# A change to a kernel

A Trainium2 kernel in Tile for eight cores. Each change is traced through the code before it is run; then its result is given, and at the end why.

## The inputs

From the reference program:

~~~python
kernel_name = 'mk_adj_seq_d1_adj_r2_a7f8b7'
~~~

The reference program's inputs, by name, type and shape, before any split over the cores:

~~~text
x: bfloat16 [8, 1024, 256]
adj: bfloat16 [8, 1024, 1024]
L0_gnn_Wq: bfloat16 [256, 256]
L0_gnn_bq: bfloat16 [256]
L0_gnn_Wk: bfloat16 [256, 256]
L0_gnn_bk: bfloat16 [256]
L0_gnn_Wv: bfloat16 [256, 256]
L0_gnn_bv: bfloat16 [256]
L0_gnn_Wo: bfloat16 [256, 256]
L0_gnn_bo: bfloat16 [256]
L0_gnn_gamma: bfloat16 [256]
L0_gnn_beta: bfloat16 [256]
~~~

## The kernel

This version passes the check below.

~~~python
import math
import concourse.bass as bass
from concourse import mybir
from concourse.libnrt import ArmIdentity, PhysicalAddress, get_dma_mask_from_physical
from concourse.masks import make_identity
BF = mybir.dt.bfloat16
F32 = mybir.dt.float32
AF = mybir.ActivationFunctionType
OP = mybir.AluOpType
N, D, H, DK = 1024, 256, 8, 32
NT = N // 128
CH = [(0, 2), (2, 2), (4, 2), (6, 1), (7, 1)]
SCALE = 1.0 / math.sqrt(DK)
LOGICAL = [ArmIdentity(k, n=128).logical for k in range(128)]
def input_shard_spec():
    b = ("core_a", "core_b", "hbm")
    return {"x": (b, None, None), "adj": (b, None, None)}
def kernel(tc, ins, outs):
    nc = tc.nc
    x, adj, out = ins["x"][:, :, :], ins["adj"][:, :, :], outs[0][:, :, :]
    W = {k: ins["L0_gnn_W" + k][:, :] for k in "qkvo"}
    B = {k: ins["L0_gnn_b" + k][:] for k in "qkvo"}
    with (
        tc.tile_pool(name="const", bufs=1) as cp,
        tc.tile_pool(name="work", bufs=4) as wp,
        tc.tile_pool(name="small", bufs=3) as sp,
        tc.tile_pool(name="ps_s", bufs=3, space=bass.MemoryType.PSUM) as ps_s,
        tc.tile_pool(name="ps_o", bufs=1, space=bass.MemoryType.PSUM) as ps_o,
        tc.tile_pool(name="ps_m", bufs=1, space=bass.MemoryType.PSUM) as ps_m,
    ):
        ident = cp.tile([128, 128], BF, name="ident")
        make_identity(nc, ident[:])
        xr = x[0].rearrange("(p t) d -> p t d", t=NT)
        ar = adj[0].rearrange("(p t) k -> p t k", t=NT)
        xs = [cp.tile([128, 2, D], BF, name=f"xs{i}") for i in range(4)]
        wn = {k: cp.tile([128, 2, D], BF, name=f"wn_{k}") for k in "qkvo"}
        adjn = [cp.tile([128, nt, N], BF, name=f"adjn{c}") for c, (_, nt) in enumerate(CH)]
        b8 = cp.tile([6, 128], BF, name="b8")
        bo = cp.tile([1, D], BF, name="bo")
        gb = cp.tile([128, 2, D], BF, name="gb")
        def load_x(eng, i):
            eng.dma_start(xs[i][:], xr[:, 2 * i : 2 * i + 2, :])
        def load_w(eng, k):
            eng.dma_start(wn[k][:], W[k].rearrange("(a p) d -> p a d", p=128))
        def load_adj(eng, c):
            t0, nt = CH[c]
            eng.dma_start(adjn[c][:], ar[:, t0 : t0 + nt, :])
        load_x(nc.sync, 0)
        load_w(nc.scalar, "k")
        load_w(nc.sync, "q")
        nc.scalar.dma_start(b8[0:2, :], B["q"].rearrange("(g p) -> g p", p=128))
        nc.scalar.dma_start(b8[2:4, :], B["k"].rearrange("(g p) -> g p", p=128))
        load_x(nc.sync, 1)
        load_adj(nc.sync, 0)
        load_w(nc.scalar, "v")
        load_x(nc.sync, 2)
        load_x(nc.sync, 3)
        load_adj(nc.sync, 1)
        nc.gpsimd.dma_start(b8[4:6, :], B["v"].rearrange("(g p) -> g p", p=128))
        load_w(nc.sync, "o")
        nc.gpsimd.dma_start(bo[:], B["o"].unsqueeze(0))
        nc.gpsimd.dma_start(gb[:, 0, :], ins["L0_gnn_gamma"][:].unsqueeze(0).to_broadcast([128, D]))
        nc.gpsimd.dma_start(gb[:, 1, :], ins["L0_gnn_beta"][:].unsqueeze(0).to_broadcast([128, D]))
        for c in range(2, len(CH)):
            load_adj(nc.sync, c)
        one = cp.tile([128, 128], BF, name="one")
        nc.vector.memset(one[:], 1.0)
        mhalf = cp.tile([128, 2], F32, name="mhalf")
        nc.vector.memset(mhalf[:], -0.5)
        warm = sp.tile([128, 1], F32, name="warm")
        nc.scalar.activation(warm[:], mhalf[:, 0:1], AF.Exp)
        wT = {k: cp.tile([128, 2, D], BF, name=f"wT_{k}") for k in "qkvo"}
        xT = [cp.tile([128, 2, 256], BF, name=f"xT{i}") for i in range(4)]
        qT = [cp.tile([128, 2, nt * 128], BF, name=f"qT{c}") for c, (_, nt) in enumerate(CH)]
        kT = [cp.tile([128, 2, 256], BF, name=f"kT{i}") for i in range(4)]
        v_sb = [cp.tile([128, 2, H, DK + 1], BF, name=f"v{i}") for i in range(4)]
        for i in range(4):
            nc.vector.memset(v_sb[i][:, :, :, DK : DK + 1], 1.0)
        adjT = [cp.tile([128, NT, nt, 128], BF, name=f"adjT{c}") for c, (_, nt) in enumerate(CH)]
        bT = cp.tile([128, 6], F32, name="bT")
        bvT = cp.tile([128, 2], BF, name="bvT")
        brow = cp.tile([1, D], BF, name="brow")
        def ps(pool, shape, dt):
            return (
                ps_s.tile(shape, dt, name="s_ps", tag="s") if pool == "s" else ps_m.tile(shape, dt, name="m_ps", tag="m")
            )
        def evict(eng, dst, src, bias=None):
            if eng is nc.scalar:
                if bias is None:
                    nc.scalar.copy(dst, src)
                else:
                    nc.scalar.activation(dst, src, AF.Identity, bias=bias)
            elif bias is None:
                nc.vector.tensor_copy(dst, src)
            else:
                nc.vector.tensor_scalar(dst, src, bias, None, op0=OP.add)
        def w_part(k, gs, pool, eng):
            pt = ps(pool, [128, 2, D], BF)
            for a in range(2):
                for g in gs:
                    nc.tensor.transpose(
                        pt[:, a, g * 128 : (g + 1) * 128], wn[k][:, g, a * 128 : (a + 1) * 128], ident[:]
                    )
            sl = slice(gs[0] * 128, (gs[-1] + 1) * 128)
            evict(eng, wT[k][:, :, sl], pt[:, :, sl])
        def x_part(i, pool, eng):
            pt = ps(pool, [128, 2, 256], BF)
            for a in range(2):
                for j in range(2):
                    nc.tensor.transpose(
                        pt[:, a, j * 128 : (j + 1) * 128], xs[i][:, j, a * 128 : (a + 1) * 128], ident[:]
                    )
            evict(eng, xT[i][:], pt[:])
        def bias_part(pool):
            pt = ps(pool, [128, 6], BF)
            nc.tensor.transpose(pt[:, 0:4], b8[0:4, :], ident[0:4, 0:4])
            nc.vector.tensor_copy(bT[:, 0:4], pt[:, 0:4])
        def proj(dst, k, g, i, sl, pool, eng):
            n = sl.stop - sl.start
            pp = ps(pool, [128, n], F32)
            for a in range(2):
                nc.tensor.matmul(
                    pp[:], wT[k][:, a, g * 128 : (g + 1) * 128], xT[i][:, a, sl], start=(a == 0), stop=(a == 1)
                )
            col = (0 if k == "q" else 2) + g
            evict(eng, dst, pp[:], bias=bT[:, col : col + 1])
        def k_part(i, g, pool, eng):
            proj(kT[i][:, g, :], "k", g, i, slice(0, 256), pool, eng)
        def q_part(c, g, pool, eng):
            t0, nt = CH[c]
            o = (t0 % 2) * 128
            proj(qT[c][:, g, :], "q", g, t0 // 2, slice(o, o + nt * 128), pool, eng)
        def v_part(i, pool, eng):
            pv_ = ps(pool, [128, 2, D], F32)
            for j in range(2):
                for a in range(2):
                    nc.tensor.matmul(
                        pv_[:, j, :], xT[i][:, a, j * 128 : (j + 1) * 128], wT["v"][:, a, :],
                        start=(a == 0), stop=(a == 1),
                    )
            evict(eng, v_sb[i][:, :, :, 0:DK], pv_[:].rearrange("p t (h d) -> p t h d", h=H))
        def brow_part(pool):
            pt = ps(pool, [128, 6], BF)
            nc.tensor.transpose(pt[:, 0:6], b8[:], ident[0:6, 0:6])
            nc.vector.tensor_copy(bvT[:], pt[:, 4:6])
            pb = ps(pool, [1, D], F32)
            for a in range(2):
                nc.tensor.matmul(pb[:], bvT[:, a : a + 1], wT["o"][:, a, :], start=(a == 0), stop=False)
            nc.tensor.matmul(pb[:], one[0:1, 0:1], bo[:], start=False, stop=True)
            nc.vector.tensor_copy(brow[:], pb[:])
        def adj_part(c, hf, pool):
            nt = CH[c][1]
            nj = 8 // nt
            pt = ps(pool, [128, nj, nt, 128], BF)
            src = adjn[c][:].rearrange("p t (k j) -> p t j k", j=NT)
            for j in range(nj):
                for t in range(nt):
                    nc.tensor.transpose(pt[:, j, t, :], src[:, t, hf * nj + j, :], ident[:])
            nc.vector.tensor_scalar(adjT[c][:, hf * nj : hf * nj + nj, :, :], pt[:], 1e-8, None, op0=OP.max)
        onat = [cp.tile([128, nt, 2, 128], BF, name=f"onat{c}") for c, (_, nt) in enumerate(CH)]
        oT = [cp.tile([128, 2, nt * 128], BF, name=f"oT{c}") for c, (_, nt) in enumerate(CH)]
        ysb = [cp.tile([128, nt, D], BF, name=f"ysb{c}") for c, (_, nt) in enumerate(CH)]
        recv = [cp.tile([128, 8, nt * D], BF, name=f"recv{c}") for c, (_, nt) in enumerate(CH)]
        outv = out.rearrange("r (p t) d -> p r t d", t=NT)
        def tail(c):
            t0, nt = CH[c]
            last = c == len(CH) - 1
            py = ps("m", [128, nt, D], F32)
            for t in range(nt):
                tt = t0 + t
                nc.tensor.matmul(py[:, t, :], ident[:], xs[tt // 2][:, tt % 2, :], start=True, stop=False)
                nc.tensor.matmul(py[:, t, :], one[0:1, :], brow[:], start=False, stop=False)
                for g in range(2):
                    nc.tensor.matmul(
                        py[:, t, :], oT[c][:, g, t * 128 : (t + 1) * 128], wT["o"][:, g, :],
                        start=False, stop=(g == 1),
                    )
            st = sp.tile([128, nt, 6], F32, name="st")
            mv = sp.tile([128, nt, 2], F32, name="mv")
            rs = sp.tile([128, nt], F32, name="rs")
            for t in range(nt):
                nc.vector.bn_stats(st[:, t, :], py[:, t, :])
                nc.vector.bn_aggr(mv[:, t, :], st[:, t, :])
            nc.vector.tensor_scalar(rs[:], mv[:, :, 1], 1e-5, None, op0=OP.add)
            nc.gpsimd.tensor_tensor(rs[:], rs[:], mhalf[:, 0:nt], op=OP.pow)
            z = sp.tile([128, nt, D], BF, name="z")
            for t in range(nt):
                nc.vector.tensor_scalar(
                    z[:, t, :], py[:, t, :], mv[:, t, 0:1], rs[:, t : t + 1], op0=OP.subtract, op1=OP.mult
                )
            eng = nc.vector if last else nc.gpsimd
            eng.tensor_tensor(z[:], z[:], gb[:, 0:1, :].to_broadcast([128, nt, D]), op=OP.mult)
            eng.tensor_tensor(ysb[c][:], z[:], gb[:, 1:2, :].to_broadcast([128, nt, D]), op=OP.add)
        with tc.collective(
            replica_groups=[list(range(8))], shared_outs=[r[:] for r in recv], sems=len(CH)
        ) as cc:
            def exchange(c):
                t0, nt = CH[c]
                for arm in tc.SwitchCoreId([mybir.EngineType.Pool, mybir.EngineType.SP], n=128):
                    me = arm.logical % 8
                    base = int(arm) // 8 * 8
                    zero = next(PhysicalAddress.from_phys(k) for k in range(base, base + 8) if LOGICAL[k] % 8 == 0)
                    if me:
                        cc.remote_dma(
                            recv[c][:, me, :],
                            ysb[c][:].rearrange("p t d -> p (t d)"),
                            remote_sem=cc.sems[c],
                            pid=zero.pnc,
                            routing_id=zero.rid,
                            dma_engine_mask=get_dma_mask_from_physical(arm.pa.phys, zero.phys),
                        )
                    else:
                        total = sum(
                            bin(get_dma_mask_from_physical(k, zero.phys)).count("1")
                            for k in range(base, base + 8)
                            if k != zero.phys
                        )
                        if c == 0:
                            cc.wait_entry_barrier(synchronizes=[recv[0][:]])
                        cc.wait_inc(cc.sems[c], total, acquire=[recv[c][:]])
                        nc.sync.dma_start(outv[:, 0, t0 : t0 + nt, :], ysb[c][:])
                        nc.sync.dma_start(
                            outv[:, 1:8, t0 : t0 + nt, :],
                            recv[c][:, 1:8, :].rearrange("p r (t d) -> p r t d", t=nt),
                        )
            bats = []
            for c, (t0, nt) in enumerate(CH):
                for g in range(2):
                    nb = 2 * nt
                    bats += [(c, g, i, nb) for i in range(nb)]
            sps, pms, ops = {}, {}, {}
            def score(b):
                c, g, i, nb = bats[b]
                nt = CH[c][1]
                nk = NT // nb
                s = [ps_s.tile([128, 2, nk, nt * 128], F32, name="s_ps", tag="s") for _ in range(2)]
                for k2 in range(nk):
                    kt = i * nk + k2
                    for h in range(4):
                        r = h * DK
                        nc.tensor.matmul(
                            s[h // 2][:, h % 2, k2, :],
                            kT[kt // 2][r : r + DK, g, (kt % 2) * 128 : (kt % 2) * 128 + 128],
                            qT[c][r : r + DK, g, :],
                            start=True,
                            stop=True,
                        )
                sps[b] = s
            def soft(b):
                c, g, i, nb = bats[b]
                nt = CH[c][1]
                nk = NT // nb
                pe = wp.tile([128, 4, 512], BF, name="pe")
                s = sps.pop(b)
                for pr in range(2):
                    nc.scalar.activation(
                        pe[:, 2 * pr : 2 * pr + 2, :], s[pr][:].rearrange("p h k q -> p h (k q)"), AF.Exp, scale=SCALE
                    )
                pm = wp.tile([128, 4, nk, nt * 128], BF, name="pm")
                hs = [slice(0, 4)] if 0 < b < len(bats) - 1 else [slice(0, 2), slice(2, 4)]
                for sl in hs:
                    nc.vector.tensor_tensor(
                        pm[:, sl].rearrange("p h k q -> p h (k q)"),
                        pe[:, sl, :],
                        adjT[c][:, i * nk : (i + 1) * nk, :, :]
                        .rearrange("p k t q -> p (k t q)")
                        .unsqueeze(1)
                        .to_broadcast([128, sl.stop - sl.start, 512]),
                        op=OP.mult,
                    )
                pms[b] = pm
            def pv(b):
                c, g, i, nb = bats[b]
                nt = CH[c][1]
                nk = NT // nb
                if i == 0:
                    ops[c, g] = ps_o.tile([128, nt, 4, DK + 1], F32, name="o_ps", tag="o")
                o, pm = ops[c, g], pms.pop(b)
                for k2 in range(nk):
                    kt = i * nk + k2
                    for h in range(4):
                        for t in range(nt):
                            nc.tensor.matmul(
                                o[:, t, h, :],
                                pm[:, h, k2, t * 128 : (t + 1) * 128],
                                v_sb[kt // 2][:, kt % 2, g * 4 + h, :],
                                start=(i == 0 and k2 == 0 and h == 0 and t == 0),
                                stop=(i == nb - 1 and k2 == nk - 1 and h == 3 and t == nt - 1),
                                skip_group_check=True,
                            )
                if i == nb - 1:
                    rc = sp.tile([128, nt, 4, 1], F32, name="rc")
                    nc.vector.reciprocal(rc[:], o[:, :, :, DK : DK + 1])
                    nc.vector.tensor_tensor(
                        onat[c][:, :, g, :].rearrange("p t (h d) -> p t h d", h=4),
                        o[:, :, :, 0:DK],
                        rc[:].to_broadcast([128, nt, 4, DK]),
                        op=OP.mult,
                    )
            def o_part(c, g):
                nt = CH[c][1]
                pt = ps("m", [128, nt, 128], BF)
                for t in range(nt):
                    nc.tensor.transpose(pt[:, t, :], onat[c][:, t, g, :], ident[:])
                nc.vector.tensor_copy(oT[c][:, g, :], pt[:].rearrange("p t q -> p (t q)"))
            S_, V_ = nc.scalar, nc.vector
            bias_part("m")
            w_part("k", [0], "s", V_)
            x_part(0, "s", S_)
            w_part("q", [0], "s", V_)
            k_part(0, 0, "s", V_)
            q_part(0, 0, "s", S_)
            score(0)
            x_part(1, "m", S_)
            k_part(1, 0, "m", V_)
            score(1)
            adj_part(0, 0, "m")
            w_part("v", [0, 1], "m", V_)
            v_part(0, "m", V_)
            soft(0)
            todo = {
                0: [lambda: x_part(2, "m", V_), lambda: k_part(2, 0, "m", V_), lambda: v_part(1, "m", V_)],
                1: [lambda: x_part(3, "m", V_), lambda: k_part(3, 0, "m", V_), lambda: adj_part(0, 1, "m")],
                2: [lambda: v_part(2, "m", V_), lambda: w_part("k", [1], "m", V_), lambda: w_part("q", [1], "m", V_),
                    lambda: k_part(0, 1, "m", V_), lambda: q_part(0, 1, "m", V_)],
                3: [lambda: v_part(3, "m", V_), lambda: k_part(1, 1, "m", V_)],
                4: [lambda: k_part(2, 1, "m", V_), lambda: k_part(3, 1, "m", V_), lambda: q_part(1, 0, "m", V_)],
                5: [lambda: adj_part(1, 0, "m"), lambda: w_part("o", [0, 1], "m", V_)],
                6: [lambda: adj_part(1, 1, "m"), lambda: q_part(1, 1, "m", V_)],
                7: [lambda: brow_part("m")],
            }
            def add(b, *fs):
                todo.setdefault(b, []).extend(fs)
            first = {c: min(b for b in range(len(bats)) if bats[b][0] == c) for c in range(len(CH))}
            for c in range(2, len(CH)):
                nb = bats[first[c]][3]
                f = first[c]
                add(f - 4, lambda c=c: q_part(c, 0, "m", V_))
                add(f - 3, lambda c=c: adj_part(c, 0, "m"))
                if CH[c][1] == 2:
                    add(f - 2, lambda c=c: adj_part(c, 1, "m"))
                add(f - 2, lambda c=c: q_part(c, 1, "m", V_))
            for c in range(len(CH)):
                f, nb = first[c], bats[first[c]][3]
                add(f + nb + 1, lambda c=c: o_part(c, 0))
                if c + 1 < len(CH):
                    add(f + 2 * nb + 1, lambda c=c: o_part(c, 1), lambda c=c: tail(c))
                    add(f + 2 * nb + 2, lambda c=c: exchange(c))
            n = len(bats)
            for b in range(n):
                if b:
                    soft(b)
                if b == 0:
                    pass
                elif b + 1 < n:
                    score(b + 1)
                if b:
                    pv(b - 1)
                for f in todo.get(b, []):
                    f()
            pv(n - 1)
            o_part(len(CH) - 1, 1)
            tail(len(CH) - 1)
            exchange(len(CH) - 1)
~~~

## The check

Each version is built for the chip and then run in the instruction-level simulator with its race detector on. The run must end, and the outputs must be finite and agree with the reference within bounds. A version can fail by a data race, a semaphore race, a deadlock, NaN or inf, wrong values, a read of memory that it has not written, or a refusal by the build. The simulator fills memory that was never written with NaN and refuses most reads of bytes that still belong to an earlier tile. Tile gives a tile its slot at its first write; tiles of one tag take their slots in the order in which the code first writes them, while other ready work may be reordered; a deadlock over slots is found when the kernel is built.

## Change 1, to the kernel above

~~~diff
--- before.py
+++ after.py
@@ -23,7 +23,7 @@
     with (
         tc.tile_pool(name="const", bufs=1) as cp,
         tc.tile_pool(name="work", bufs=4) as wp,
-        tc.tile_pool(name="small", bufs=3) as sp,
+        tc.tile_pool(name="small", bufs=4) as sp,
         tc.tile_pool(name="ps_s", bufs=3, space=bass.MemoryType.PSUM) as ps_s,
         tc.tile_pool(name="ps_o", bufs=1, space=bass.MemoryType.PSUM) as ps_o,
         tc.tile_pool(name="ps_m", bufs=1, space=bass.MemoryType.PSUM) as ps_m,
@@ -47,23 +47,22 @@
             eng.dma_start(adjn[c][:], ar[:, t0 : t0 + nt, :])
         load_x(nc.sync, 0)
         load_w(nc.scalar, "k")
-        load_w(nc.sync, "q")
-        nc.scalar.dma_start(b8[0:2, :], B["q"].rearrange("(g p) -> g p", p=128))
-        nc.scalar.dma_start(b8[2:4, :], B["k"].rearrange("(g p) -> g p", p=128))
         load_x(nc.sync, 1)
-        load_adj(nc.sync, 0)
-        load_w(nc.scalar, "v")
+        load_w(nc.scalar, "q")
+        for i, k in enumerate("qkv"):
+            nc.gpsimd.dma_start(b8[2 * i : 2 * i + 2, :], B[k].rearrange("(g p) -> g p", p=128))
         load_x(nc.sync, 2)
         load_x(nc.sync, 3)
+        load_w(nc.sync, "v")
+        load_adj(nc.sync, 0)
         load_adj(nc.sync, 1)
-        nc.gpsimd.dma_start(b8[4:6, :], B["v"].rearrange("(g p) -> g p", p=128))
         load_w(nc.sync, "o")
-        nc.gpsimd.dma_start(bo[:], B["o"].unsqueeze(0))
-        nc.gpsimd.dma_start(gb[:, 0, :], ins["L0_gnn_gamma"][:].unsqueeze(0).to_broadcast([128, D]))
-        nc.gpsimd.dma_start(gb[:, 1, :], ins["L0_gnn_beta"][:].unsqueeze(0).to_broadcast([128, D]))
+        nc.sync.dma_start(bo[:], B["o"].unsqueeze(0))
+        nc.sync.dma_start(gb[:, 0, :], ins["L0_gnn_gamma"][:].unsqueeze(0).to_broadcast([128, D]))
+        nc.sync.dma_start(gb[:, 1, :], ins["L0_gnn_beta"][:].unsqueeze(0).to_broadcast([128, D]))
         for c in range(2, len(CH)):
             load_adj(nc.sync, c)
-        one = cp.tile([128, 128], BF, name="one")
+        one = cp.tile([128, 512], BF, name="one")
         nc.vector.memset(one[:], 1.0)
         mhalf = cp.tile([128, 2], F32, name="mhalf")
         nc.vector.memset(mhalf[:], -0.5)
@@ -71,19 +70,27 @@
         nc.scalar.activation(warm[:], mhalf[:, 0:1], AF.Exp)
         wT = {k: cp.tile([128, 2, D], BF, name=f"wT_{k}") for k in "qkvo"}
         xT = [cp.tile([128, 2, 256], BF, name=f"xT{i}") for i in range(4)]
-        qT = [cp.tile([128, 2, nt * 128], BF, name=f"qT{c}") for c, (_, nt) in enumerate(CH)]
-        kT = [cp.tile([128, 2, 256], BF, name=f"kT{i}") for i in range(4)]
-        v_sb = [cp.tile([128, 2, H, DK + 1], BF, name=f"v{i}") for i in range(4)]
-        for i in range(4):
-            nc.vector.memset(v_sb[i][:, :, :, DK : DK + 1], 1.0)
+        qT = cp.tile([128, 2, N], BF, name="qT")
+        kT = cp.tile([128, 2, N], BF, name="kT")
+        v_sb = cp.tile([128, NT, H, DK + 1], BF, name="v_sb")
+        nc.vector.memset(v_sb[:, :, :, DK : DK + 1], 1.0)
         adjT = [cp.tile([128, NT, nt, 128], BF, name=f"adjT{c}") for c, (_, nt) in enumerate(CH)]
         bT = cp.tile([128, 6], F32, name="bT")
         bvT = cp.tile([128, 2], BF, name="bvT")
         brow = cp.tile([1, D], BF, name="brow")
+        onat = [cp.tile([128, nt, 2, 128], BF, name=f"onat{c}") for c, (_, nt) in enumerate(CH)]
+        oT = [cp.tile([128, 2, nt * 128], BF, name=f"oT{c}") for c, (_, nt) in enumerate(CH)]
+        ysb = [cp.tile([128, nt, D], BF, name=f"ysb{c}") for c, (_, nt) in enumerate(CH)]
+        recv = [cp.tile([128, 8, nt * D], BF, name=f"recv{c}") for c, (_, nt) in enumerate(CH)]
+        outv = out.rearrange("r (p t) d -> p r t d", t=NT)
+        S_, V_ = nc.scalar, nc.vector
+        LAST = len(CH) - 1
         def ps(pool, shape, dt):
-            return (
-                ps_s.tile(shape, dt, name="s_ps", tag="s") if pool == "s" else ps_m.tile(shape, dt, name="m_ps", tag="m")
-            )
+            if pool == "s":
+                return ps_s.tile(shape, dt, name="s_ps", tag="s")
+            if pool == "o":
+                return ps_o.tile(shape, dt, name="o_ps", tag="o")
+            return ps_m.tile(shape, dt, name="m_ps", tag="m")
         def evict(eng, dst, src, bias=None):
             if eng is nc.scalar:
                 if bias is None:
@@ -94,103 +101,122 @@
                 nc.vector.tensor_copy(dst, src)
             else:
                 nc.vector.tensor_scalar(dst, src, bias, None, op0=OP.add)
-        def w_part(k, gs, pool, eng):
-            pt = ps(pool, [128, 2, D], BF)
+        def w_mm(pt, k, gs):
             for a in range(2):
-                for g in gs:
+                for n, g in enumerate(gs):
                     nc.tensor.transpose(
-                        pt[:, a, g * 128 : (g + 1) * 128], wn[k][:, g, a * 128 : (a + 1) * 128], ident[:]
-                    )
-            sl = slice(gs[0] * 128, (gs[-1] + 1) * 128)
-            evict(eng, wT[k][:, :, sl], pt[:, :, sl])
-        def x_part(i, pool, eng):
-            pt = ps(pool, [128, 2, 256], BF)
+                        pt[:, a, n * 128 : (n + 1) * 128], wn[k][:, g, a * 128 : (a + 1) * 128], ident[:]
+                    )
+        def x_mm(pt, i):
             for a in range(2):
                 for j in range(2):
                     nc.tensor.transpose(
                         pt[:, a, j * 128 : (j + 1) * 128], xs[i][:, j, a * 128 : (a + 1) * 128], ident[:]
                     )
-            evict(eng, xT[i][:], pt[:])
-        def bias_part(pool):
-            pt = ps(pool, [128, 6], BF)
-            nc.tensor.transpose(pt[:, 0:4], b8[0:4, :], ident[0:4, 0:4])
-            nc.vector.tensor_copy(bT[:, 0:4], pt[:, 0:4])
-        def proj(dst, k, g, i, sl, pool, eng):
-            n = sl.stop - sl.start
-            pp = ps(pool, [128, n], F32)
+        def proj_mm(pp, k, g, i):
             for a in range(2):
                 nc.tensor.matmul(
-                    pp[:], wT[k][:, a, g * 128 : (g + 1) * 128], xT[i][:, a, sl], start=(a == 0), stop=(a == 1)
+                    pp, wT[k][:, a, g * 128 : (g + 1) * 128], xT[i][:, a, :], start=(a == 0), stop=(a == 1)
                 )
-            col = (0 if k == "q" else 2) + g
-            evict(eng, dst, pp[:], bias=bT[:, col : col + 1])
-        def k_part(i, g, pool, eng):
-            proj(kT[i][:, g, :], "k", g, i, slice(0, 256), pool, eng)
-        def q_part(c, g, pool, eng):
-            t0, nt = CH[c]
-            o = (t0 % 2) * 128
-            proj(qT[c][:, g, :], "q", g, t0 // 2, slice(o, o + nt * 128), pool, eng)
-        def v_part(i, pool, eng):
-            pv_ = ps(pool, [128, 2, D], F32)
+        def w_step(k, pool="m"):
+            pt = ps(pool, [128, 2, 256], BF)
+            w_mm(pt, k, [0, 1])
+            return lambda: evict(V_, wT[k][:], pt[:])
+        def wkq1_step():
+            pt = ps("m", [128, 2, 2, 128], BF)
+            w_mm(pt[:, 0], "k", [1])
+            w_mm(pt[:, 1], "q", [1])
+            def ev():
+                evict(V_, wT["k"][:, :, 128:256], pt[:, 0])
+                evict(V_, wT["q"][:, :, 128:256], pt[:, 1])
+            return ev
+        def p_step(k, g, pairs, pool="m"):
+            pp = ps(pool, [128, len(pairs) * 256], F32)
+            for n, i in enumerate(pairs):
+                proj_mm(pp[:, n * 256 : (n + 1) * 256], k, g, i)
+            dst = (kT if k == "k" else qT)[:, g, pairs[0] * 256 : (pairs[-1] + 1) * 256]
+            col = (2 if k == "k" else 0) + g
+            return lambda: evict(V_, dst, pp[:], bias=bT[:, col : col + 1])
+        def v_step(i, pool="m"):
+            pp = ps(pool, [128, 2, D], F32)
             for j in range(2):
                 for a in range(2):
                     nc.tensor.matmul(
-                        pv_[:, j, :], xT[i][:, a, j * 128 : (j + 1) * 128], wT["v"][:, a, :],
+                        pp[:, j, :], xT[i][:, a, j * 128 : (j + 1) * 128], wT["v"][:, a, :],
                         start=(a == 0), stop=(a == 1),
                     )
-            evict(eng, v_sb[i][:, :, :, 0:DK], pv_[:].rearrange("p t (h d) -> p t h d", h=H))
-        def brow_part(pool):
-            pt = ps(pool, [128, 6], BF)
-            nc.tensor.transpose(pt[:, 0:6], b8[:], ident[0:6, 0:6])
-            nc.vector.tensor_copy(bvT[:], pt[:, 4:6])
-            pb = ps(pool, [1, D], F32)
+            return lambda: evict(
+                V_, v_sb[:, 2 * i : 2 * i + 2, :, 0:DK], pp[:].rearrange("p t (h d) -> p t h d", h=H)
+            )
+        def brow_step():
+            pb = ps("m", [1, D], F32)
             for a in range(2):
                 nc.tensor.matmul(pb[:], bvT[:, a : a + 1], wT["o"][:, a, :], start=(a == 0), stop=False)
             nc.tensor.matmul(pb[:], one[0:1, 0:1], bo[:], start=False, stop=True)
-            nc.vector.tensor_copy(brow[:], pb[:])
-        def adj_part(c, hf, pool):
+            return lambda: evict(V_, brow[:], pb[:])
+        def adj_step(c, hf):
             nt = CH[c][1]
             nj = 8 // nt
-            pt = ps(pool, [128, nj, nt, 128], BF)
+            pt = ps("m", [128, nj, nt, 128], BF)
             src = adjn[c][:].rearrange("p t (k j) -> p t j k", j=NT)
             for j in range(nj):
                 for t in range(nt):
                     nc.tensor.transpose(pt[:, j, t, :], src[:, t, hf * nj + j, :], ident[:])
-            nc.vector.tensor_scalar(adjT[c][:, hf * nj : hf * nj + nj, :, :], pt[:], 1e-8, None, op0=OP.max)
-        onat = [cp.tile([128, nt, 2, 128], BF, name=f"onat{c}") for c, (_, nt) in enumerate(CH)]
-        oT = [cp.tile([128, 2, nt * 128], BF, name=f"oT{c}") for c, (_, nt) in enumerate(CH)]
-        ysb = [cp.tile([128, nt, D], BF, name=f"ysb{c}") for c, (_, nt) in enumerate(CH)]
-        recv = [cp.tile([128, 8, nt * D], BF, name=f"recv{c}") for c, (_, nt) in enumerate(CH)]
-        outv = out.rearrange("r (p t) d -> p r t d", t=NT)
-        def tail(c):
+            return lambda: nc.vector.tensor_scalar(
+                adjT[c][:, hf * nj : hf * nj + nj, :, :], pt[:], 1e-8, None, op0=OP.max
+            )
+        def o_step(c, gs):
+            nt = CH[c][1]
+            pt = ps("m", [128, len(gs), nt, 128], BF)
+            for n, g in enumerate(gs):
+                for t in range(nt):
+                    nc.tensor.transpose(pt[:, n, t, :], onat[c][:, t, g, :], ident[:])
+            return lambda: evict(
+                V_, oT[c][:, gs[0] : gs[-1] + 1, :], pt[:].rearrange("p g t q -> p g (t q)")
+            )
+        def y_step(c):
             t0, nt = CH[c]
-            last = c == len(CH) - 1
             py = ps("m", [128, nt, D], F32)
             for t in range(nt):
                 tt = t0 + t
                 nc.tensor.matmul(py[:, t, :], ident[:], xs[tt // 2][:, tt % 2, :], start=True, stop=False)
-                nc.tensor.matmul(py[:, t, :], one[0:1, :], brow[:], start=False, stop=False)
+                nc.tensor.matmul(py[:, t, :], one[0:1, 0:128], brow[:], start=False, stop=False)
                 for g in range(2):
                     nc.tensor.matmul(
                         py[:, t, :], oT[c][:, g, t * 128 : (t + 1) * 128], wT["o"][:, g, :],
                         start=False, stop=(g == 1),
                     )
-            st = sp.tile([128, nt, 6], F32, name="st")
-            mv = sp.tile([128, nt, 2], F32, name="mv")
-            rs = sp.tile([128, nt], F32, name="rs")
-            for t in range(nt):
-                nc.vector.bn_stats(st[:, t, :], py[:, t, :])
-                nc.vector.bn_aggr(mv[:, t, :], st[:, t, :])
-            nc.vector.tensor_scalar(rs[:], mv[:, :, 1], 1e-5, None, op0=OP.add)
-            nc.gpsimd.tensor_tensor(rs[:], rs[:], mhalf[:, 0:nt], op=OP.pow)
-            z = sp.tile([128, nt, D], BF, name="z")
-            for t in range(nt):
-                nc.vector.tensor_scalar(
-                    z[:, t, :], py[:, t, :], mv[:, t, 0:1], rs[:, t : t + 1], op0=OP.subtract, op1=OP.mult
-                )
-            eng = nc.vector if last else nc.gpsimd
-            eng.tensor_tensor(z[:], z[:], gb[:, 0:1, :].to_broadcast([128, nt, D]), op=OP.mult)
-            eng.tensor_tensor(ysb[c][:], z[:], gb[:, 1:2, :].to_broadcast([128, nt, D]), op=OP.add)
+            def ev():
+                st = sp.tile([128, nt, 6], F32, name="st")
+                mv = sp.tile([128, nt, 2], F32, name="mv")
+                rs = sp.tile([128, nt], F32, name="rs")
+                z = sp.tile([128, nt, D], F32, name="z")
+                for t in range(nt):
+                    nc.vector.bn_stats(st[:, t, :], py[:, t, :])
+                if c != LAST:
+                    ysrc = sp.tile([128, nt, D], F32, name="ysrc")
+                    nc.vector.tensor_copy(ysrc[:], py[:])
+                for t in range(nt):
+                    nc.vector.bn_aggr(mv[:, t, :], st[:, t, :])
+                nc.vector.tensor_scalar(rs[:], mv[:, :, 1], 1e-5, None, op0=OP.add)
+                nc.gpsimd.tensor_tensor(rs[:], rs[:], mhalf[:, 0:nt], op=OP.pow)
+                if c == LAST:
+                    for t in range(nt):
+                        nc.vector.scalar_tensor_tensor(
+                            z[:, t, :], py[:, t, :], mv[:, t, 0:1], gb[:, 0, :], op0=OP.subtract, op1=OP.mult
+                        )
+                        nc.vector.scalar_tensor_tensor(
+                            ysb[c][:, t, :], z[:, t, :], rs[:, t : t + 1], gb[:, 1, :], op0=OP.mult, op1=OP.add
+                        )
+                else:
+                    for t in range(nt):
+                        nc.gpsimd.tensor_scalar(
+                            z[:, t, :], ysrc[:, t, :], mv[:, t, 0:1], rs[:, t : t + 1],
+                            op0=OP.subtract, op1=OP.mult,
+                        )
+                    nc.gpsimd.tensor_tensor(z[:], z[:], gb[:, 0:1, :].to_broadcast([128, nt, D]), op=OP.mult)
+                    nc.gpsimd.tensor_tensor(ysb[c][:], z[:], gb[:, 1:2, :].to_broadcast([128, nt, D]), op=OP.add)
+            return ev
         with tc.collective(
             replica_groups=[list(range(8))], shared_outs=[r[:] for r in recv], sems=len(CH)
         ) as cc:
@@ -228,67 +254,74 @@
                 for g in range(2):
                     nb = 2 * nt
                     bats += [(c, g, i, nb) for i in range(nb)]
-            sps, pms, ops = {}, {}, {}
+            n = len(bats)
+            sps, pes, pms, ops = {}, {}, {}, {}
             def score(b):
                 c, g, i, nb = bats[b]
-                nt = CH[c][1]
+                t0, nt = CH[c]
                 nk = NT // nb
-                s = [ps_s.tile([128, 2, nk, nt * 128], F32, name="s_ps", tag="s") for _ in range(2)]
+                s = [ps("s", [128, 2, nk, nt * 128], F32) for _ in range(2)]
                 for k2 in range(nk):
                     kt = i * nk + k2
                     for h in range(4):
                         r = h * DK
                         nc.tensor.matmul(
                             s[h // 2][:, h % 2, k2, :],
-                            kT[kt // 2][r : r + DK, g, (kt % 2) * 128 : (kt % 2) * 128 + 128],
-                            qT[c][r : r + DK, g, :],
+                            kT[r : r + DK, g, kt * 128 : (kt + 1) * 128],
+                            qT[r : r + DK, g, t0 * 128 : (t0 + nt) * 128],
                             start=True,
                             stop=True,
                         )
                 sps[b] = s
             def soft(b):
+                pes[b] = wp.tile([128, 4, 512], BF, name="pe")
+                s = sps.pop(b)
+                for pr in range(2):
+                    nc.scalar.activation(
+                        pes[b][:, 2 * pr : 2 * pr + 2, :],
+                        s[pr][:].rearrange("p h k q -> p h (k q)"),
+                        AF.Exp,
+                        scale=SCALE,
+                    )
+            def mask(b, eng, lo, hi):
                 c, g, i, nb = bats[b]
                 nt = CH[c][1]
                 nk = NT // nb
-                pe = wp.tile([128, 4, 512], BF, name="pe")
-                s = sps.pop(b)
-                for pr in range(2):
-                    nc.scalar.activation(
-                        pe[:, 2 * pr : 2 * pr + 2, :], s[pr][:].rearrange("p h k q -> p h (k q)"), AF.Exp, scale=SCALE
-                    )
-                pm = wp.tile([128, 4, nk, nt * 128], BF, name="pm")
-                hs = [slice(0, 4)] if 0 < b < len(bats) - 1 else [slice(0, 2), slice(2, 4)]
-                for sl in hs:
-                    nc.vector.tensor_tensor(
-                        pm[:, sl].rearrange("p h k q -> p h (k q)"),
-                        pe[:, sl, :],
-                        adjT[c][:, i * nk : (i + 1) * nk, :, :]
-                        .rearrange("p k t q -> p (k t q)")
-                        .unsqueeze(1)
-                        .to_broadcast([128, sl.stop - sl.start, 512]),
-                        op=OP.mult,
-                    )
-                pms[b] = pm
+                if b not in pms:
+                    pms[b] = wp.tile([128, 4, nk, nt * 128], BF, name="pm")
+                eng.tensor_tensor(
+                    pms[b][:, lo:hi].rearrange("p h k q -> p h (k q)"),
+                    pes[b][:, lo:hi, :],
+                    adjT[c][:, i * nk : (i + 1) * nk, :, :]
+                    .rearrange("p k t q -> p (k t q)")
+                    .unsqueeze(1)
+                    .to_broadcast([128, hi - lo, 512]),
+                    op=OP.mult,
+                )
             def pv(b):
                 c, g, i, nb = bats[b]
                 nt = CH[c][1]
                 nk = NT // nb
                 if i == 0:
-                    ops[c, g] = ps_o.tile([128, nt, 4, DK + 1], F32, name="o_ps", tag="o")
-                o, pm = ops[c, g], pms.pop(b)
-                for k2 in range(nk):
-                    kt = i * nk + k2
-                    for h in range(4):
+                    ops[c, g] = ps("o", [128, nt, 4, DK + 1], F32)
+                o, pm = ops[c, g], pms[b]
+                for h in range(4):
+                    for k2 in range(nk):
+                        kt = i * nk + k2
                         for t in range(nt):
                             nc.tensor.matmul(
                                 o[:, t, h, :],
                                 pm[:, h, k2, t * 128 : (t + 1) * 128],
-                                v_sb[kt // 2][:, kt % 2, g * 4 + h, :],
+                                v_sb[:, kt, g * 4 + h, :],
                                 start=(i == 0 and k2 == 0 and h == 0 and t == 0),
                                 stop=(i == nb - 1 and k2 == nk - 1 and h == 3 and t == nt - 1),
                                 skip_group_check=True,
                             )
+            def norm(b):
+                c, g, i, nb = bats[b]
+                nt = CH[c][1]
                 if i == nb - 1:
+                    o = ops[c, g]
                     rc = sp.tile([128, nt, 4, 1], F32, name="rc")
                     nc.vector.reciprocal(rc[:], o[:, :, :, DK : DK + 1])
                     nc.vector.tensor_tensor(
@@ -297,68 +330,109 @@
                         rc[:].to_broadcast([128, nt, 4, DK]),
                         op=OP.mult,
                     )
-            def o_part(c, g):
-                nt = CH[c][1]
-                pt = ps("m", [128, nt, 128], BF)
-                for t in range(nt):
-                    nc.tensor.transpose(pt[:, t, :], onat[c][:, t, g, :], ident[:])
-                nc.vector.tensor_copy(oT[c][:, g, :], pt[:].rearrange("p t q -> p (t q)"))
-            S_, V_ = nc.scalar, nc.vector
-            bias_part("m")
-            w_part("k", [0], "s", V_)
-            x_part(0, "s", S_)
-            w_part("q", [0], "s", V_)
-            k_part(0, 0, "s", V_)
-            q_part(0, 0, "s", S_)
-            score(0)
-            x_part(1, "m", S_)
-            k_part(1, 0, "m", V_)
-            score(1)
-            adj_part(0, 0, "m")
-            w_part("v", [0, 1], "m", V_)
-            v_part(0, "m", V_)
-            soft(0)
-            todo = {
-                0: [lambda: x_part(2, "m", V_), lambda: k_part(2, 0, "m", V_), lambda: v_part(1, "m", V_)],
-                1: [lambda: x_part(3, "m", V_), lambda: k_part(3, 0, "m", V_), lambda: adj_part(0, 1, "m")],
-                2: [lambda: v_part(2, "m", V_), lambda: w_part("k", [1], "m", V_), lambda: w_part("q", [1], "m", V_),
-                    lambda: k_part(0, 1, "m", V_), lambda: q_part(0, 1, "m", V_)],
-                3: [lambda: v_part(3, "m", V_), lambda: k_part(1, 1, "m", V_)],
-                4: [lambda: k_part(2, 1, "m", V_), lambda: k_part(3, 1, "m", V_), lambda: q_part(1, 0, "m", V_)],
-                5: [lambda: adj_part(1, 0, "m"), lambda: w_part("o", [0, 1], "m", V_)],
-                6: [lambda: adj_part(1, 1, "m"), lambda: q_part(1, 1, "m", V_)],
-                7: [lambda: brow_part("m")],
-            }
-            def add(b, *fs):
-                todo.setdefault(b, []).extend(fs)
-            first = {c: min(b for b in range(len(bats)) if bats[b][0] == c) for c in range(len(CH))}
-            for c in range(2, len(CH)):
-                nb = bats[first[c]][3]
-                f = first[c]
-                add(f - 4, lambda c=c: q_part(c, 0, "m", V_))
-                add(f - 3, lambda c=c: adj_part(c, 0, "m"))
-                if CH[c][1] == 2:
-                    add(f - 2, lambda c=c: adj_part(c, 1, "m"))
-                add(f - 2, lambda c=c: q_part(c, 1, "m", V_))
-            for c in range(len(CH)):
-                f, nb = first[c], bats[first[c]][3]
-                add(f + nb + 1, lambda c=c: o_part(c, 0))
-                if c + 1 < len(CH):
-                    add(f + 2 * nb + 1, lambda c=c: o_part(c, 1), lambda c=c: tail(c))
-                    add(f + 2 * nb + 2, lambda c=c: exchange(c))
-            n = len(bats)
-            for b in range(n):
-                if b:
-                    soft(b)
-                if b == 0:
-                    pass
-                elif b + 1 < n:
-                    score(b + 1)
-                if b:
-                    pv(b - 1)
-                for f in todo.get(b, []):
-                    f()
-            pv(n - 1)
-            o_part(len(CH) - 1, 1)
-            tail(len(CH) - 1)
-            exchange(len(CH) - 1)
+            ET = mybir.EngineType
+            with tc.manual_schedule(engines={ET.PE, ET.DVE, ET.Activation, ET.Pool}):
+                wu = ps("m", [128, 512], F32)
+                for _ in range(5):
+                    nc.tensor.matmul(wu[:], one[:, 0:128], one[:], start=True, stop=True)
+                wx = ps("s", [128, 2, 2, 512], BF)
+                w_mm(wx[:, 0, :, 0:128], "k", [0])
+                x_mm(wx[:, 1, :, 0:256], 0)
+                w_mm(wx[:, 0, :, 128:256], "q", [0])
+                evict(V_, wT["k"][:, :, 0:128], wx[:, 0, :, 0:128])
+                evict(S_, xT[0][:], wx[:, 1, :, 0:256])
+                evict(V_, wT["q"][:, :, 0:128], wx[:, 0, :, 128:256])
+                x1 = ps("o", [128, 2, 256], BF)
+                x_mm(x1, 1)
+                bp = ps("m", [128, 6], BF)
+                nc.tensor.transpose(bp[:], b8[:], ident[0:6, 0:6])
+                nc.vector.tensor_copy(bT[:], bp[:])
+                kq = ps("s", [128, 2, 512], F32)
+                proj_mm(kq[:, 0, 0:256], "k", 0, 0)
+                proj_mm(kq[:, 1, 0:256], "q", 0, 0)
+                evict(V_, kT[:, 0, 0:256], kq[:, 0, 0:256], bias=bT[:, 2:3])
+                evict(S_, qT[:, 0, 0:256], kq[:, 1, 0:256], bias=bT[:, 0:1])
+                evict(V_, xT[1][:], x1[:])
+                x2 = ps("s", [128, 2, 2, 512], BF)
+                x_mm(x2[:, 0, :, 0:256], 2)
+                x_mm(x2[:, 0, :, 256:512], 3)
+                w_mm(x2[:, 1, :, 0:256], "v", [0, 1])
+                score(0)
+                ev = p_step("k", 0, [1])
+                nc.vector.tensor_copy(bvT[:], bT[:, 4:6])
+                ev()
+                evict(V_, xT[2][:], x2[:, 0, :, 0:256])
+                evict(V_, xT[3][:], x2[:, 0, :, 256:512])
+                evict(V_, wT["v"][:], x2[:, 1, :, 0:256])
+                A, C = {}, {}
+                A[0] = [lambda: p_step("k", 0, [2, 3], "o")]
+                C[0] = [lambda: adj_step(0, 0)]
+                A[1] = [lambda: v_step(0)]
+                C[1] = [lambda: v_step(1, "o"), wkq1_step]
+                A[2] = [lambda: adj_step(0, 1)]
+                C[2] = [lambda: p_step("k", 1, [0, 1])]
+                A[3] = [lambda: p_step("q", 1, [0, 1])]
+                C[3] = [lambda: v_step(2)]
+                A[4] = [lambda: p_step("k", 1, [2, 3])]
+                C[4] = [lambda: v_step(3)]
+                A[5] = [lambda: p_step("q", 0, [1])]
+                C[5] = [lambda: adj_step(1, 0)]
+                A[6] = [lambda: w_step("o")]
+                C[6] = [lambda: adj_step(1, 1)]
+                A[7] = [brow_step]
+                C[7] = [lambda: p_step("q", 0, [2, 3])]
+                C[8] = [lambda: p_step("q", 1, [2, 3])]
+                def put(d, w, f):
+                    d.setdefault(w, []).append(f)
+                post = {}
+                f = 0
+                for c, (t0, nt) in enumerate(CH):
+                    nb = 2 * nt
+                    if c > 1:
+                        put(A, f - 3, lambda c=c: adj_step(c, 0))
+                        if nt == 2:
+                            put(A, f - 1, lambda c=c: adj_step(c, 1))
+                    if c < LAST:
+                        put(A, f + 2 * nb + 2, lambda c=c: o_step(c, [0, 1]))
+                        put(C, f + 2 * nb + 2, lambda c=c: y_step(c))
+                        post[f + 2 * nb + 4] = lambda c=c: exchange(c)
+                    else:
+                        put(A, f + nb + 2, lambda c=c: o_step(c, [0]))
+                    f += 2 * nb
+                hold = []
+                for w in range(n + 2):
+                    if w < n:
+                        soft(w)
+                        if w < n - 1:
+                            mask(w, nc.gpsimd, 0, 1)
+                        else:
+                            mask(w, nc.vector, 0, 2)
+                    for fn in A.get(w, []):
+                        hold.append(fn())
+                        if fn is not A[w][-1]:
+                            hold.pop(0)()
+                    ev_a = hold
+                    hold = []
+                    if w < 2:
+                        for e in ev_a:
+                            e()
+                        ev_a = []
+                    if 1 <= w <= n:
+                        if w - 1 < n - 1:
+                            mask(w - 1, nc.vector, 1, 4)
+                        else:
+                            mask(w - 1, nc.vector, 2, 4)
+                    for e in ev_a:
+                        e()
+                    if w >= 2:
+                        pv(w - 2)
+                        norm(w - 2)
+                    if w + 1 < n:
+                        score(w + 1)
+                    for fn in C.get(w, []):
+                        fn()()
+                    if w in post:
+                        post[w]()
+                o_step(LAST, [1])()
+                y_step(LAST)()
+                exchange(LAST)
~~~

### Trace

1. The hunks, in order.
 - `small` goes from 3 to 4 buffers.
 - The loads are reordered. `b8` comes in by three gpsimd DMAs; `bo` and `gb` move to sync. `one` grows to [128, 512].
 - `qT`, `kT` and `v_sb` become single tiles. `ps` gains pool "o".
 - The `*_part` helpers become `*_step` helpers that return a deferred evict. `y_step` adds `ysrc`, a float32 `z`, and `scalar_tensor_tensor` for the last chunk.
 - `soft` is split into `soft` and `mask`; `pv` into `pv` and `norm`, with h outside k2.
 - The driver becomes a `manual_schedule` over PE, DVE, Activation and Pool, with tables `A` and `C`, `hold`, and `post`.

2. PSUM size. A score tile is 2·2·256·4 = 4096 B for nt=2 and 2·4·128·4 = 4096 B for nt=1, so two banks. `wx`, `kq` and `x2` are also 4096 B. Three slots make 6 banks. Pool "o" peaks at [128, 512] float32 = 2048 B, one bank, and pool "m" the same. The total is 8 banks, which the Trainium skill's PSUM page gives per partition. It fits exactly.

3. SBUF. The growth is `one` (768 B), `z` at 2048·4 and `ysrc` at 2048·4, against about 32 KiB for `recv` and 32 KiB for `pe` and `pm`. The whole is well below 208 KiB, so no sum is needed.

4. Slots of tag "m" (1). Does a deferred evict leave a tile unreleased while PE wants the slot again? `hold.append(fn())` then `if fn is not A[w][-1]: hold.pop(0)()` leaves at most one deferred evict. It runs at `for e in ev_a: e()`, before `C` takes the next "m" tile. `wu` has only PE accessors, so `bp` follows it. No cycle.

5. Slots of tag "o" (1). `x1` is evicted before `A[0]` takes `p_step("k", 0, [2, 3], "o")`, which is evicted in window 0; `v_step(1, "o")` is evicted in window 1; `pv(0)` takes the slot in window 2. Each (c, g) accumulator is finished by `norm` before the next `i == 0`. Closed.

6. Slots of tag "s" (3). `wx`, `kq`, `x2`, then `score(0)` reuses the first two. `score(1)` in window 0 takes `x2`'s slot and the first one freed by `soft(0)`. The evictions of `x2` and the exps of `soft(0)` are all written earlier. Closed.

7. Operands of `score`.
 - `score(0)` reads `kT[:, 0, 0:256]` and `qT[:, 0, 0:256]`, evicted from `kq`.
 - `score(1)` reads kt 2, 3, evicted by `ev()`. `score(2)` and `score(3)` read kt 4 to 7, from `A[0]`.
 - `score(4)`, in window 3, reads g=1: keys from `C[2]`, queries from `A[3]`, evicted before `score` in that window.
 - `score(6)` uses `A[4]`; `score(8)` uses `A[5]`; `score(16)` uses `C[7]`.
 All sources precede.

8. Operands of `pv`. `pv(0)` in window 2 uses `v_step(0)`; `pv(1)` uses `v_step(1)`; `pv(2)` in window 4 uses `C[3]`; `pv(3)` in window 5 uses `C[4]`. The single `start` of each group still falls on the first matmul issued, since h=0, k2=0, t=0 is still first. Other columns find cleared bits and overwrite, as the Trainium skill's PSUM page allows for disjoint columns. Closed.

9. Operands of `mask`: `pes[b]` and `adjT[c][:, i * nk : (i + 1) * nk, :, :]`. Who writes `adjT[0]` before window 0? The loop body at w=0 runs `soft(0)`, then `mask(w, nc.gpsimd, 0, 1)`. For b=0: c=0, i=0, nb=4, nk=2, so Pool reads `adjT[0][:, 0:2, :, :]`.
 The only writer of that range is `adj_step(0, 0)`, whose evict is `adjT[c][:, hf * nj : hf * nj + nj, :, :]` with nj=4, rows 0:4. It stands in `C[0] = [lambda: adj_step(0, 0)]`, run by `for fn in C.get(w, []): fn()()` at the end of window 0. The prologue from `wu` to `evict(V_, wT["v"][:], ...)` holds no `adj_step`, and no memset touches `adjT`. So the read is written in the code before the first write of the tile.

10. Could a dependency rescue it? Dependencies come from the order in which accesses are traced, so the later DVE write is ordered after the Pool read as a write after a read, not before it. So nothing reorders them in the good direction. In the earlier kernel `adj_part(0, 0, "m")` came before `soft(0)`. Here the read precedes any write, and `adjT[0]` has not even had the first write that gives it its slot. The bytes are unwritten.

11. A second instance. In window 2, `mask(2, nc.gpsimd, 0, 1)` reads rows 4:6 of `adjT[0]`. Their writer `adj_step(0, 1)` is in `A[2]`, after the mask and with its evict held until after `mask(1)` on DVE. This is unwritten again. The DVE part of the same batch, `mask(2, nc.vector, 1, 4)`, runs in window 3 and is fine, as is `mask(0, nc.vector, 1, 4)` in window 1. Only the Pool quarter, one window earlier than the DVE part, is too early. Later chunks are covered: chunk 1 by `C[5]` and `C[6]` before window 8, chunk 2 by `A[13]` and `A[15]`, chunk 3 by `A[21]`, chunk 4 by `A[25]`.

12. Remaining places. `bT` is written whole from `bp`, and columns 2:4 are K's, matching `col`. `y_step` gives GpSimd only `ysrc` in SBUF, never PSUM, so the engine rule holds. `o_step` for c=0 is in window 10, after `norm(7)` in window 9; the exchange is in window 12, after `ysb[0]`. For c=3 the post is at 32, inside `range(n + 2)`. Batch 31 is masked 0:2 then 2:4 on DVE. These close.

13. Weighing. The fault of step 9 is certain on every schedule and is met in the first window: Pool multiplies by `adjT[0]` before anything has filled it. With the NaN fill, the product would carry NaN into `pm` and the output, so NaN is the second reading; a builder refusal of a slotless tile is a third. The first event is the read of never-written memory.

Verdict before the run: it reads memory that it has not written, or goes out of bounds (chance of passing: 3 in 100).

### Result

The version read memory that it had not written, or went out of bounds.

~~~text
concourse.bass_interp.WorkerFailure: Worker process crashed during simulation: 1 (exit code 1), 2 (exit code 1), 3 (exit code 1), 4 (exit code 1), 5 (exit code 1), 6 (exit code 1), 7 (exit code 1), 8 (exit code 1)
Worker 1 raised RuntimeError: Attempt to read data for sbuf tensor adjT0_170 (id: 37) accessed memory that's uninitialized
(The other workers' errors are in this exception's `raised`, and on stderr.)
~~~

## Trying a fix

Step 9 found it: `adjT0_170` is `adjT[0]`, read by Pool in `mask(w, nc.gpsimd, 0, 1)` in window 0, before `C[0]` runs its writer. Step 11's rows 4:6 need the same cure. Both `adj_step` calls must precede the Pool masks of windows 0 and 2.

~~~diff
--- before.py
+++ after.py
@@ -365,10 +365,10 @@
                 evict(V_, xT[3][:], x2[:, 0, :, 256:512])
                 evict(V_, wT["v"][:], x2[:, 1, :, 0:256])
+                adj_step(0, 0)()
                 A, C = {}, {}
                 A[0] = [lambda: p_step("k", 0, [2, 3], "o")]
-                C[0] = [lambda: adj_step(0, 0)]
+                C[0] = [lambda: adj_step(0, 1)]
                 A[1] = [lambda: v_step(0)]
                 C[1] = [lambda: v_step(1, "o"), wkq1_step]
-                A[2] = [lambda: adj_step(0, 1)]
                 C[2] = [lambda: p_step("k", 1, [0, 1])]
                 A[3] = [lambda: p_step("q", 1, [0, 1])]
~~~

Rows 0:4 of `adjT[0]` are written before window 0 and rows 4:8 at its end, ahead of the Pool masks of windows 0 and 2. Each added "m" tile follows an evicted one and is evicted at once, so the one slot cannot lock; no byte of space is added. The remaining risk is a fault hidden by the crash, such as in the exchange inside `manual_schedule` or in the new float32 tail on Pool. Chance of passing: 84 in 100.

The patched version passed the check.

The run confirms that with both `adj_step` calls ahead of the Pool masks the kernel passes in the simulator; it was not run on a chip. The patch cures the fault and keeps the Pool quarter. It gives up the later place of both steps: PE, in fixed order, meets `adjn[0]` before `A[0]` and `score(1)`. By the code, masking head 0 of batches 0 and 2 on DVE a window later would also serve. That was not run, and no run tested either `adj_step` move alone.

## Why change 1 failed

Tile takes dependencies from the order in which accesses are traced: a read waits for writes traced before it, and a later write is ordered behind the read. Before the change, `adj_part(0, 0, "m")` stood ahead of `soft(0)`, and `adj_part(0, 1, "m")`, in window 1, ahead of `soft(2)`.

A chip would be harmed too: the code gives Pool no write of `adjT[0]` to wait on, so it would multiply the exponentials by whatever the bytes held. This was not run on a chip.

The trace in hindsight. Step 9 decided it, and the result agrees. Step 11's second instance is real by the code, but the failing run stopped without showing it separately; the patched version has neither.

Step 11's `A[13]` and `A[15]` recount to f=16, f-3=13, f-1=15; `A[21]` and `A[25]` follow from f=24 and f=28. Step 3 is loose: it lists `z` at 2048·4 as growth, but 1024·3 stood there before, so `z` grows by 5120 B, and the fourth buffer of the other `small` tiles is left out; the margin is not touched.

Of step 13's readings, the simulator's refusal of the read settles against NaN and against a refusal by the build.

To carry over. When a software pipeline moves an operation, or part of one, to an earlier slot, on the same engine or another, check in every window that each operand's writer is still traced before it. Look first at the first windows, where tables such as `C[0]` produce the data at the window's end.
